# A change to a kernel

A Trainium2 kernel in raw Bass. Each change is traced through the code before it is run; then its result is given, and at the end why.

## The inputs

The reference program's inputs, by name, type and shape:

~~~text
L0_attn_x: float32 [8, 512, 128]
L0_attn_W1q: float32 [128, 128]
L0_attn_b1q: float32 [128]
L0_attn_W2q: float32 [128, 128]
L0_attn_b2q: float32 [128]
L0_attn_W1k: float32 [128, 128]
L0_attn_b1k: float32 [128]
L0_attn_W2k: float32 [128, 128]
L0_attn_b2k: float32 [128]
L0_attn_W1v: float32 [128, 128]
L0_attn_b1v: float32 [128]
L0_attn_W2v: float32 [128, 128]
L0_attn_b2v: float32 [128]
L0_attn_ln_w: float32 [128]
L0_attn_ln_b: float32 [128]
L0_ffn_w_gate: float32 [352, 128]
L0_ffn_w_up: float32 [352, 128]
L0_ffn_w_down: float32 [128, 352]
L1_attn_Wq: float32 [128, 1024]
L1_attn_bq: float32 [1024]
L1_attn_Wk: float32 [128, 64]
L1_attn_bk: float32 [64]
L1_attn_Wv: float32 [128, 64]
L1_attn_bv: float32 [64]
L1_attn_Wo: float32 [1024, 128]
L1_attn_bo: float32 [128]
L1_ffn_Wg: float32 [128, 8]
L1_ffn_bg: float32 [8]
L1_ffn_W1: float32 [8, 128, 512]
L1_ffn_b1: float32 [8, 512]
L1_ffn_W2: float32 [8, 512, 128]
L1_ffn_b2: float32 [8, 128]
~~~

## The kernel

This version passes the check below. Parts that the changes do not touch are left out, as marked.

~~~python
from contextlib import ExitStack
import numpy as np
import concourse.bass as bass
from concourse import mybir
F32 = mybir.dt.float32
F32R = mybir.dt.float32r
U32 = mybir.dt.uint32
ALU = mybir.AluOpType
ACT = mybir.ActivationFunctionType
X = mybir.AxisListType.X
P = 128
EPS = 1e-5
BLOCK = 16
FP4_MAX = 6.0
MAGIC = 1.5 * 2.0 ** 23
class Ring:
    def __init__(self, banks, order):
        self.total, self.place = [0] * banks, {}
        for n, name in enumerate(order):
            assert name not in self.place, name
            self.place[name] = (n % banks, self.total[n % banks])
            self.total[n % banks] += 1
# ... lines 23 to 26 left out
        self.engine, self.semaphore, self.count = engine, semaphore, 0
# ... lines 28 to 32 left out
    def __init__(self, kind, r, k, g=None, t=None, m=None):
        self.kind, self.r, self.k, self.g, self.t, self.m = kind, r, k, g, t, m
def two_layers(nc, a, out):
    NB, S, D = a["L0_attn_x"].shape
    TT = S // P
    I0 = a["L0_ffn_w_gate"].shape[0]
    DK = a["L1_attn_Wk"].shape[1]
    H = a["L1_attn_Wq"].shape[1] // DK
# ... lines 41 to 47 left out
    SCALE1 = 1.0 / float(np.sqrt(DK))
    assert (D, DK, TT, HC, E) == (P, 64, 4, 4, 8) and H % 4 == 0
# ... lines 50 to 53 left out
    ROW = P + 1
# ... lines 55 to 57 left out
    BEHIND = 2
    LAG = 3
    WIDE = 6
    PARTS = 4
    HEADS = 6
# ... lines 63 to 66 left out
    OUTB = 2
    WT, XT, YT, YM, TO = 4, 2, 2, 3, 8
    INSERT = {15: 8, 23: 8, 31: 7}
    assert sum(INSERT.values()) == TILES
    FIRST_BEFORE = 45
    LAST_AFTER = ATT + 8
    DIRECT = 6
# ... lines 74 to 96 stand in the diff
    SCATTER_AT = [[3, 5, 7, 9], [17, 19, 21, 23]]
    LAST_SCATTER_AT = [[0, 0, 0, 0], [1, 1, 1, 1]]
    ZERO_AT = [25 + 2 * e for e in range(E)]
    steps = [Step("pre", -1, k) for k in range(FIRST_BEFORE, ATT)]
    g_of, tile_at, count, tile = {}, {}, 0, 0
    for r in range(NB):
        for k in range(ATT):
# ... lines 104 to 106 left out
            for _ in range(INSERT.get(k, 0) if r == NB - 1 else 0):
                tile_at[tile] = count // HC
                for m in range(HC):
                    steps.append(Step("ye", r, k, count, tile, m))
# ... lines 111 to 120 left out
        r, h = divmod(gh, H)
        return g_of[r, PAIR * (h // 2) + PAIR - 2 + h % 2]
    def pair_of(st):
        return st.r * (H // 2) + st.k // PAIR
    def added(pair):
        return pair < ADDED
    def on_sum(st):
# ... lines 128 to 134 stand in the diff
    def adds_before(pair, c):
        return (TT - 1) * pair + c
    def y_of(st):
        return HC * st.t + st.m
    def behind(st, by):
        return by_g.get(st.g - by) if st.g is not None else None
    def block_end(st):
        past = behind(st, BEHIND)
        return past if past is not None and past.kind == "o" and past.k % 4 == 3 else None
    def pair_end(st, after):
        past = behind(st, BEHIND + after)
        if past is None or past.kind != "o" or past.k % PAIR != PAIR - 1:
            return None
        return past.r * (H // 2) + past.k // PAIR
    def add_event(st):
        if st.kind != "o":
            return None
        for at_, c in ADD_AT.items():
            pair, s = divmod(ATT * st.r + st.k - at_, PAIR)
            if s == 0 and 0 <= pair and added(pair):
# ... lines 155 to 158 left out
    def tile_end(st):
        past = behind(st, LAG + 1)
        return past.t if past is not None and past.kind == "ye" and past.m == HC - 1 else None
# ... lines 162 to 167 left out
    def row_steps(st):
        if st.kind == "ye":
            return []
        return [(r, k) for r, k in ((st.r - 1, st.k + ATT), (st.r, st.k)) if 0 <= r and (k < ATT or r == NB - 1 or st.r > r)]
    def head_events(st):
        if st.kind not in ("pre", "o"):
# ... lines 174 to 176 left out
        here, total = gh // 2, H // 2 * NB
        if s == TT + 1 and 0 <= here + 1 < total:
            events.append(("mt", here + 1))
        if s % 2 == 0:
            pair, j = (here + 1, s // 2 + 2) if s < TT else (here + 2, s // 2 - 2)
            if 0 <= pair < total:
                events.append(("mx", pair, j))
        if s == QUERY_AT and 0 <= here + 2 < total:
# ... lines 185 to 187 left out
        if st.kind not in ("pre", "o") or st.k % PAIR != QUERY_AT + 1:
            return None
        pair = (H * st.r + 2 * (st.k // PAIR)) // 2 + 2
# ... lines 191 to 198 left out
    def norm_at(r):
        at_ = {p: k + (SUM_LATER if added(r * (H // 2) + p) else 0) for p, k in enumerate(NORM_AT)}
# ... lines 201 to 206 left out
        if st.kind not in ("pre", "o"):
# ... lines 208 to 211 left out
        if st.kind not in ("pre", "o") or st.r + 1 >= NB or st.k not in BEGIN_AT:
            return []
        return [(BEGIN_AT[st.k], st.r + 1)]
    def l0_uses(n, s):
        return {
            1: [("x0t", n)], 3: [("hq", n), ("hk", n), ("hv", n)], 5: [("qt", n), ("kt", n), ("v0", n)],
# ... lines 218 to 226 left out
    for st in steps:
# ... lines 228 to 231 left out
    for st in steps:
# ... lines 233 to 236 left out
        elif st.kind == "ye" and st.m == 0:
# ... lines 238 to 247 left out
    with ctx:
        def sb(name, shape, dt=F32):
            return ctx.enter_context(nc.sbuf_tensor(name, shape, dt))
        def sem(name):
            return ctx.enter_context(nc.semaphore(name))
        wq_h, wq_l = sb("wq_h", [P, H, DK], F32R), sb("wq_l", [P, H, DK], F32R)
        wk_h, wk_l = sb("wk_h", [P, 2, DK], F32R), sb("wk_l", [P, 2, DK], F32R)
        wvg_h, wvg_l = sb("wvg_h", [P, DK + E], F32R), sb("wvg_l", [P, DK + E], F32R)
# ... lines 256 to 260 left out
        b2v_row, lnw_row, lnb_row = sb("b2v_row", [P, P]), sb("lnw_row", [P, P]), sb("lnb_row", [P, P])
        bo_row = sb("bo_row", [P, P])
        bq, bk, bq_two = sb("bq", [P, H]), sb("bk", [P, 1]), sb("bq_two", [P, H // 2])
        bv_row, bg_row = sb("bv_row", [P, DK]), sb("bg_row", [P, E])
        ident, causal = sb("ident", [P, P]), sb("causal", [P, P])
        before, every = sb("before", [P, P]), sb("every", [P, P])
# ... lines 267 to 273 left out
        x0t, v0 = over("x0t", [P, S], 0), over("v0", [P, TT, P], 0)
# ... lines 275 to 291 left out
        k_hl, k_h1 = sb("k_hl", [P, 2, S], F32R), sb("k_h1", [P, 2, S], F32R)
        k_a, k_b = sb("k_a", [P, 2, S], F32R), sb("k_b", [P, 2, S], F32R)
        q_x = sb("q_x", [P, 2, S], F32R)
        v_w, ones = sb("v_w", [P, 2, TT, DK]), sb("ones", [P, TILE])
        wide = sb("wide", [P, WIDE, S])
# ... lines 297 to 299 left out
        total = nc.alloc_sbuf_tensor_at("total", [P, 2, 2, S], F32, offset=sum_at)
# ... lines 301 to 305 left out
        on = sb("on", [P, H // 4, S])
# ... lines 307 to 334 left out
        zeros = sb("zeros", [P, TT * ROW])
        bank = [ctx.enter_context(nc.psum_tensor(f"bank{i}", [P, S], F32)) for i in range(8)]
        ps_small, ps_first, ps_out = bank[0:SMALL], bank[4:6], bank[6:8]
        w_small, x_loaded = sem("w_small"), sem("x_loaded")
        w_q = [sem(f"w_q{i}") for i in range(2)]
        w_fp4, w_l0 = [sem(f"w_fp4_{i}") for i in range(3)], sem("w_l0")
        consts, ones_set = sem("consts"), sem("ones_set")
        split_h, split_l, bias_set = sem("split_h"), sem("split_l"), sem("bias_set")
        w_staged = [sem(f"w_staged{i}") for i in range(4)]
        expert_h, expert_l = sem("expert_h"), sem("expert_l")
        w_stored = [sem(f"w_stored{i}") for i in range(4)]
        small_full = [sem(f"small_full{i}") for i in range(SMALL)]
        small_free = [sem(f"small_free{i}") for i in range(SMALL)]
        first_full, wide_full = sem("first_full"), sem("wide_full")
        lo_done, second_done = sem("lo_done"), sem("second_done")
# ... lines 350 to 356 stand in the diff
        inverted, inverse_stored = sem("inverted"), sem("inverse_stored")
        inv_loaded = [sem(f"inv_loaded{i}") for i in range(2)]
        normed = sem("normed")
        logits_ready, gate_exp, picked = sem("logits_ready"), sem("gate_exp"), sem("picked")
        routed, numbered, scattered = sem("routed"), sem("numbered"), sem("scattered")
        zeroed = [sem(f"zeroed{i}") for i in range(2)]
        table_set, tile_hi = sem("table_set"), sem("tile_hi")
        wt_loaded = [sem(f"wt_loaded{i}") for i in range(WT)]
        xm_loaded = [sem(f"xm_loaded{i}") for i in range(XT)]
        to_set, y_scattered = sem("to_set"), [sem(f"y_scattered{i}") for i in range(TO)]
        yab_loaded = [sem(f"yab_loaded{i}") for i in range(NB)]
        resident, out_ready, stored = sem("resident"), sem("out_ready"), sem("stored")
# ... lines 369 to 375 stand in the diff
        stage_vg = raw[:, 2, DK:2 * DK + E]
        stage_gate, stage_up = wide[:, 0, 0:IC * P], wide[:, 1, 0:IC * P]
        stage_down = on[:, 0, 0:I0]
        fp4_stages = [(stage_gate, IC * NBD), (stage_up, IC * NBD), (stage_down, NBI)]
        def read_out(eng, name):
            i, n = ring.at(name)
# ... lines 382 to 393 left out
        def _(sp):
            def early(dst, src):
                sp.dma_start(dst, src).then_inc(w_l0, 16)
# ... lines 397 to 400 left out
            for n, (dst, src) in enumerate(((stage_gate, a["L0_ffn_w_gate"]), (stage_up, a["L0_ffn_w_up"]))):
                full = P * (IC - 1)
                sp.dma_start(dst[:, 0:full].rearrange("p (c k) -> p c k", c=IC - 1),
                             src[0:full, :].rearrange("(c p) k -> p c k", p=P)).then_inc(w_fp4[n], 16)
                sp.dma_start(dst[0:IW[-1], full:], src[full:, :]).then_inc(w_fp4[n], 16)
# ... lines 406 to 410 left out
            for t, w in ((b2v_row, "L0_attn_b2v"), (lnw_row, "L0_attn_ln_w"), (lnb_row, "L0_attn_ln_b")):
# ... lines 412 to 415 left out
            def stage_expert(j):
# ... lines 417 to 420 left out
                dst = stage[:, j % 4, :]
                sp.dma_start(dst.rearrange("p (c f) -> p c f", c=HC) if second else dst, src).then_inc(w_staged[j % 4], 16)
# ... lines 423 to 425 left out
            def load_inverse(pair):
                sp.wait_ge(normed, max(pair - 1, 0))
                for b in range(2):
                    sp.dma_start(inv[DK * b:DK * b + DK, pair % 2, :], scratch_r[2 * (pair % 2) + b].partition_broadcast(DK))\
                      .then_inc(inv_loaded[pair % 2], 16)
            def sums_and_inverses(r, k):
                for p in range(H // 2):
# ... lines 433 to 436 left out
                    later = SUM_LATER if added(pair) else 0
                    if k == PAIR * p + 12 + later:
# ... lines 439 to 442 left out
                        if added(pair):
# ... lines 444 to 448 left out
                    if k == PAIR * p + 12 + later and p % 2 == 1:
# ... lines 450 to 452 left out
                        if added(pair):
# ... lines 454 to 464 left out
            def copy_queries(pair):
                sp.wait_ge(qx_done, pair + 1)
                for b in range(2):
                    gh, here = 2 * pair + b, slice(DK * b, DK * b + DK)
                    if gh >= HEADS:
                        sp.wait_ge(first_full, last_step(gh - HEADS) + 1)
                    for half in range(2):
                        sp.dma_start(q_hh[DK * half:DK * half + DK, gh % HEADS, :].bitcast(F32), q_x[here, pair % 2, :].bitcast(F32))\
# ... lines 473 to 501 left out
            for st in steps:
# ... lines 503 to 516 left out
                if st.kind in ("o", "ye") and st.r == NB - 1:
# ... lines 518 to 520 left out
                    if st.kind == "o" and st.k in WEIGHTS_AT:
                        load_tile_weights(WEIGHTS_AT.index(st.k))
                    if st.kind == "o" and st.k == ROWS_AT:
# ... lines 524 to 541 left out
        def _(pool):
            pool.memset(power[:], -0.5).then_inc(consts, 1)
# ... lines 544 to 550 left out
            pool.affine_select(out=ident[:], in_=ident[:], compare_op=ALU.not_equal, fill=1.0, base=0,
                               pattern=[[-1, P]], channel_multiplier=1).then_inc(consts, 1)
            pool.affine_select(out=causal[:], in_=causal[:], compare_op=ALU.is_ge, fill=0.0, base=0,
                               pattern=[[1, P]], channel_multiplier=-1).then_inc(consts, 1)
            pool.affine_select(out=earlier[:], in_=earlier[:], compare_op=ALU.is_gt, fill=0.0, base=0,
                               pattern=[[1, E], [-1, E]], channel_multiplier=0).then_inc(consts, 1)
            pool.affine_select(out=before[:], in_=before[:], compare_op=ALU.is_gt, fill=0.0, base=0,
                               pattern=[[1, P]], channel_multiplier=-1).then_inc(consts, 1)
            pool.wait_ge(consts, 5)
            roots = [0]
            def root():
                roots[0] += 1
                pool.wait_ge(var_set, roots[0])
                pool.tensor_tensor(rs[:, 1, :], rs[:, 0, :], power[:], ALU.pow).then_inc(root_set, 1)
            root()
            pool.memset(every[:], 1.0).then_inc(consts, 1)
            pool.memset(ones[:], 1.0)
            pool.iota(tile_no[:], [[1, TILES]], 0, 0, allow_small_or_imprecise_dtypes=True).then_inc(consts, 1)
# ... lines 569 to 577 stand in the diff
            pool.tensor_tensor(wvg_l[:], stage_vg, wvg_h[:].bitcast(F32), ALU.subtract)
            for n in range(2):
                pool.wait_ge(split_h, n + 2)
# ... lines 581 to 586 stand in the diff
            def scatter(n, b, i):
                if i == 0:
                    if n or b:
                        pool.wait_ge(scattered, (2 * n + b) * TT * 16)
                    pool.iota(xr[:, :, P], [[2 * P, TT]], 1 + 2 * S * n + b, 2, allow_small_or_imprecise_dtypes=True)\
                        .then_inc(numbered, 1)
                    pool.wait_ge(numbered, 2 * n + b + 1)
# ... lines 594 to 596 left out
                pool.indirect_dma_start(x_rows, bass.IndirectOffsetOnAxis(ap=slot_u[:, b, i:i + 1], axis=0),
                                        xr[:, i, :], None).then_inc(scattered, 16)
            def split_expert(j):
                e, second = divmod(j, 2)
                pool.wait_ge(expert_h, j + 1)
                hi, lo = (w_t[:, e % WT, 2 * second + d, :] for d in range(2))
                pool.tensor_tensor(lo, stage[:, j % 4, :], hi.bitcast(F32), ALU.subtract).then_inc(expert_l, 1)
# ... lines 604 to 612 stand in the diff
                pool.dma_start(total[:, pair % 2], wide[:, i:i + 2, :], accum_op=ALU.add).then_inc(add_done, 16)
            root()
            root()
            pool.wait_ge(consts, N_CONSTS)
            pool.dma_start(x_rows[E * ZONE:, :].rearrange("(p i) c -> p (i c)", p=P), zeros[:]).then_inc(zeroed[0], 16)
            for n in range(2):
                for e in range(E):
                    zero(n, e)
            root()
            for st in steps:
# ... lines 623 to 626 left out
                if add_event(st) is not None:
                    add(*add_event(st))
# ... lines 629 to 648 left out
        def _(act):
            def small(dst, src):
                act.dma_start(dst, src).then_inc(w_small, 16)
# ... lines 652 to 658 left out
            small(bk[:], a["L1_attn_bk"])
# ... lines 660 to 662 left out
            def l0(n, s):
                if s == 2:
                    drain(("x0t", n), lambda ps: act.activation(x0t[:], ps[:], ACT.Identity))
                if s == 4:
                    for j, name in enumerate(("hq", "hk", "hv")):
                        drain((name, n), lambda ps: act.activation(hid0[:, j, :], ps[:], ACT.Gelu, bias=b0[:, j:j + 1]))
                if s == 6:
                    for j, name in enumerate(("qt", "kt")):
                        drain((name, n), lambda ps: act.activation(qk0[:, j, :], ps[:], ACT.Identity,
                                                                   bias=b0[:, 3 + j:4 + j]))
                if s == 8:
                    for j in range(TT - 1):
                        ps, _ = filled(act, ("s0", n, j))
                        act.activation(s0t[:, j, P * (j + 1):], ps[:, P * (j + 1):], ACT.Identity, scale=SCALE0)\
                           .then_inc(s0_spread, 1)
                if s == 10:
                    drain(("o0", n), lambda ps: act.activation(v0[:], ps[:].rearrange("p (i d) -> p i d", i=TT),
                                                               ACT.Identity))
                if s == 14:
                    drain(("xqt", n), lambda ps: act.activation(xqt[:], ps[:], ACT.Identity))
# ... lines 683 to 685 left out
                if s in (20, 22, 24, 26):
# ... lines 687 to 690 left out
                    def out_of(ps):
                        act.activation(hqt[:, i % 2, 0:IC - 1, :],
                                       ps[:, 0:(IC - 1) * P].rearrange("p (c t) -> p c t", c=IC - 1), ACT.Identity)
                        return act.activation(hqt[0:last, i % 2, IC - 1, :], ps[0:last, (IC - 1) * P:IC * P],
                                              ACT.Identity)
                    drain(("ht", n, i), out_of)
            def round_q(pair):
# ... lines 698 to 702 left out
                act.activation(q_x[:, pair % 2, :], ps[:], ACT.Identity, bias=bq_two[:, p:p + 1]).then_inc(qx_done, 1)
            def copy_m(pair):
                ps, free = filled(act, ("mt", pair))
                act.wait_ge(m_loaded[pair % 2], pair // 2 * 16)
                act.activation(mrow[:, pair % 2, :], ps[0:2 * TT, 0:P], ACT.Identity).then_inc(free, 1)
            def store_m(pair):
                read_out(act, ("mt", pair))
                at_ = (2 * pair) % HEADS
                act.dma_start(q_lm[DK:DK + 1, at_:at_ + 2, :].bitcast(F32), mrow[:, pair % 2, :].bitcast(F32))\
                   .then_inc(m_loaded[pair % 2], 16)
            def begin(use, n):
                if use == "xt":
                    ps, _ = filled(act, ("xt", n))
# ... lines 716 to 725 stand in the diff
                    if n < 2:
                        w, src = (wg0, wu0)[n][:, P * c:P * c + IW[c]], ps[:, 0:IW[c]]
                    else:
                        w, src = wd0[0:IW[c], c, :], ps[0:IW[c], 0:P]
                    act.activation(w, src, ACT.Identity).then_inc(free, 1)
            def split_expert(j):
                e, second = divmod(j, 2)
# ... lines 733 to 735 left out
                act.activation(w_t[:, e % WT, 2 * second, :], stage[:, j % 4, :], ACT.Identity).then_inc(expert_h, 1)
            for s in range(L0_SLOTS):
                if s == 4:
                    act.wait_ge(w_l0, N_EARLY * 16)
# ... lines 740 to 742 left out
                if s == 8:
                    act.wait_ge(w_small, N_SMALL * 16)
                    for b in range(2):
                        rows = slice(DK * b, DK * b + DK)
                        act.activation(bq_two[rows, :], bq[rows, b:H:2], ACT.Identity).then_inc(bias_set, 1)
                    for wk in copies(wk_h):
                        act.activation(wk, stage_k, ACT.Identity)
                    act.activation(wvg_h[:], stage_vg, ACT.Identity).then_inc(split_h, 1)
                    for n in range(2):
                        act.wait_ge(w_q[n], 16)
                        src = raw[:, n, :].rearrange("p (h d) -> p h d", d=DK)
                        act.activation(wq_h[:, 8 * n:8 * n + 8], src, ACT.Identity).then_inc(split_h, 1)
            act.wait_ge(split_l, 2)
            act.wait_ge(bias_set, 2)
            act.wait_ge(consts, N_CONSTS)
            for st in steps:
                if st.kind in ("o", "ye"):
                    act.wait_ge(first_full, st.g + 1)
# ... lines 761 to 774 stand in the diff
                        if st.m == 0:
                            act.wait_ge(wt_loaded[st.t % WT], 48 * (st.t // WT + 1))
                        for dst in (part_h[:, y_of(st) % PARTS, :], wide[:, wide_at[st.g], :]):
                            ins = act.activation(dst, ps, ACT.Gelu_apprx_tanh, bias=b_t[:, st.t % WT, st.m:st.m + 1])
                        ins.then_inc(wide_full, 1)
                for event in head_events(st):
# ... lines 781 to 785 left out
                    if event[0] == "mt":
                        store_m(event[1])
                for _, n, s in l0_events(st):
                    l0(n, s)
                for use, n in begin_events(st):
                    begin(use, n)
# ... lines 792 to 798 stand in the diff
                    act.activation(raw[:, pair % RAW, :], ps_out[0][:], ACT.Identity).then_inc(out_free[0], 1)
                pair = pair_end(st, 4)
                if pair is not None and added(pair):
# ... lines 802 to 808 stand in the diff
                    act.activation(sraw[:, pair % 2, :], ps_out[1][:], ACT.Identity).then_inc(out_free[1], 1)
                if st.kind == "o" and st.r == 0 and st.k in SPLIT_STEPS:
                    split_expert(SPLIT_STEPS.index(st.k))
        @block.vector
        def _(dve):
            link = Links(dve, dve_link)
            roots = [0]
            def fp4(src, dst, blocks, last, tags=(None, None, None)):
                n = blocks * BLOCK
                v = lambda t: t.rearrange("p (b k) -> p b k", k=BLOCK)
                wide_ = lambda t: t.unsqueeze(2).to_broadcast([P, blocks, BLOCK])
                peak, scale, inverse = qs[:, 0, 0:blocks], qs[:, 1, 0:blocks], qs[:, 2, 0:blocks]
                link(dve.tensor_reduce(peak, v(src), X, ALU.max, apply_absolute_value=True))
                link(dve.tensor_scalar(scale, peak, 1.0 / FP4_MAX, 1e-12, ALU.mult, ALU.max))
                link(dve.reciprocal(inverse, scale))
                link(dve.tensor_scalar(inverse, inverse, 1.0 - 2.0 ** -22, None, ALU.mult))
                if tags[0] is not None:
                    yield tags[0]
                link(dve.tensor_tensor(v(t1[:, 0:n]), v(src), wide_(inverse), ALU.mult))
# ... lines 828 to 831 left out
                link(dve.tensor_scalar(t2[:, 0:n], t2[:, 0:n], 1.0, 1.5 * 2.0 ** 22, ALU.max, ALU.mult))
                link(dve.tensor_tensor(t1[:, 0:n], t1[:, 0:n], t2[:, 0:n], ALU.add))
# ... lines 834 to 836 left out
                last(dve.tensor_tensor(v(dst), v(t1[:, 0:n]), wide_(scale), ALU.mult))
            def norm(dst, src, last, tag):
                for i in range(TT):
                    ins = dve.bn_stats(stats[:, i, :], src[:, i, :])
                link(ins)
                for i in range(TT):
                    ins = dve.bn_aggr(mv[:, i, :], stats[:, i, :])
                link(ins)
                yield tag
                var, root, half = rs[:, 0, :], rs[:, 1, :], rs[:, 2, :]
                dve.tensor_scalar(var, mv[:, :, 1], EPS, None, ALU.add).then_inc(var_set, 1)
# ... lines 848 to 850 left out
                link(dve.scalar_tensor_tensor(half, root, -0.5, root, ALU.mult, ALU.mult))
                link(dve.tensor_tensor(half, half, var, ALU.mult))
                link(dve.scalar_tensor_tensor(root, half, 1.5, root, ALU.add, ALU.mult))
                yield tag
                for i in range(TT):
                    ins = dve.tensor_scalar(dst[:, i, :], src[:, i, :], mv[:, i, 0:1], rs[:, 1, i:i + 1],
                                            ALU.subtract, ALU.mult)
                last(ins)
            def full(name):
                return filled(dve, name)
            def l0(n):
                def wide_(t):
                    return t[:].unsqueeze(1).to_broadcast([P, TT, P])
                yield 0
                dve.wait_ge(x_loaded, (n + 1) * 16)
                yield from norm(xn, xin, lambda ins: ins.then_inc(x0_done, 1), 0)
                yield 2
                dve.wait_ge(x0_done, n + 1)
                quantise = fp4(xn[:].rearrange("p i d -> p (i d)"), xq[:], TT * NBD,
                               lambda ins: ins.then_inc(xq_done, 1), (2, 4, 8))
                yield next(quantise)
                yield next(quantise)
                last_product = next(quantise)
                yield 6
                ps, free = full(("v0", n))
                dve.tensor_tensor(v0[:], ps[:].rearrange("p (i d) -> p i d", i=TT), wide_(b2v_row), ALU.add)\
# ... lines 877 to 883 stand in the diff
                        dve.wait_ge(s0_spread, (TT - 1) * n + j + 1)
                    dve.scalar_tensor_tensor(s0t[:, j, P * j:P * j + P], ps[:, P * j:P * j + P],
                                             SCALE0, causal[:], ALU.mult, ALU.mult).then_inc(free, 1)
                yield last_product
                for _ in quantise:
                    pass
                def down(i):
                    ps, free = full(("dn", n, i))
                    x = xres[:, n, i, :] if i == TT - 1 else xin[:, i, :]
                    dve.tensor_tensor(x, x, ps[:, 0:P], ALU.add).then_inc(free, 1)
                def attended(tag):
# ... lines 895 to 902 stand in the diff
                    if i == 0:
                        read_out(dve, ("g0", n, TT - 1))
                    if i >= 2:
                        down(i - 2)
                    ps, free = full(("u0", n, i))
                    dve.tensor_tensor(sg[:, i, :], sg[:, i, :], ps[:, 0:I0], ALU.mult).then_inc(free, 1)
                    read_out(dve, ("u0", n, i))
                    yield from fp4(sg[:, i, :], sg[:, i, :], NBI, lambda ins: ins.then_inc(hq_done, 1), (s, s, None))
# ... lines 911 to 918 stand in the diff
                read_out(dve, ("dn", n, TT - 2))
                link(dve.tensor_tensor(xres[:, n, :, :], xin[:], v0[:], ALU.add))
                yield 28
                down(TT - 1)
                read_out(dve, ("dn", n, TT - 1))
                if n:
                    dve.wait_ge(scattered, 2 * TT * n * 16)
                yield from norm(xr[:, :, 0:P], xres[:, n, :, :], lambda ins: ins.then_inc(x1_done, 1), 28)
            def lo_q(pair):
                ps, free = full(("q", pair))
                dve.wait_ge(qx_done, pair + 1)
                for b in range(2):
                    gh, rows = 2 * pair + b, slice(DK * b, DK * b + DK)
# ... lines 932 to 934 left out
                    ins = dve.scalar_tensor_tensor(q_lm[0:DK, gh % HEADS, :], ps[rows, :], bq[rows, h:h + 1],
                                                   q_x[rows, pair % 2, :].bitcast(F32), ALU.add, ALU.subtract)
                ins.then_inc(free, 1)
# ... lines 938 to 943 left out
            def begin(use, n):
                i = n % 2
                if use == "xt":
                    dve.wait_ge(xh_done, n + 1)
                    ps, free = full(("xt", n))
                    dve.tensor_tensor(x_l[:], ps[:], x_h[:].bitcast(F32), ALU.subtract).then_inc(free, 1)
                if use == "k":
                    dve.wait_ge(k_rounded, n + 1)
                    ps, free = full(("k", n))
                    dve.scalar_tensor_tensor(k_hl[DK:, i, :], ps[DK:, :], bk[DK:, 0:1],
                                             k_hl[DK:, i, :].bitcast(F32), ALU.add, ALU.subtract).then_inc(free, 1)
                if use == "vg":
                    ps, free = full(("vg", n))
                    both = ps[:, 0:TT * (DK + E)].rearrange("p (i d) -> p i d", i=TT)
                    dve.tensor_tensor(v_w[:, i, :, 0:DK], both[:, :, 0:DK],
                                      bv_row[:].unsqueeze(1).to_broadcast([P, TT, DK]), ALU.add)
                    dve.tensor_tensor(gp[:], both[:, :, DK:], bg_row[:].unsqueeze(1).to_broadcast([P, TT, E]), ALU.add)\
# ... lines 961 to 964 left out
            def gates(n):
                dve.wait_ge(gate_exp, n + 1)
                link(dve.tensor_reduce(gs[:, 1, :], gp[:], X, ALU.add))
                link(dve.reciprocal(gs[:, 2, :], gs[:, 1, :]))
                link(dve.tensor_tensor(gp[:], gp[:], over_e(gs[:, 2, :]), ALU.mult))
# ... lines 970 to 978 left out
                link(dve.tensor_tensor(flat, flat, earlier[:].rearrange("p j o -> p (j o)").unsqueeze(1)
                                       .to_broadcast([P, TT, E * E]), ALU.mult))
                link(dve.tensor_tensor(gcmp[:], gcmp[:], geq[:], ALU.add))
                chosen = picked_t[:].rearrange("p i e -> p (i e)")
                link(dve.tensor_reduce(chosen, gcmp[:], X, ALU.add))
                link(dve.scalar_tensor_tensor(gsel[:].rearrange("p i e -> p (i e)"), chosen, 1.5,
                                              gp[:].rearrange("p i e -> p (i e)"), ALU.is_lt, ALU.mult))
                dve.tensor_scalar(chosen, chosen, 1.5, None, ALU.is_lt).then_inc(picked, 1)
                yield
                link(dve.tensor_reduce(gs[:, 3, :], gsel[:], X, ALU.add))
                link(dve.tensor_scalar(gs[:, 3, :], gs[:, 3, :], 1e-8, None, ALU.add))
                link(dve.reciprocal(gs[:, 3, :], gs[:, 3, :]))
                link(dve.tensor_tensor(gsel[:], gsel[:], over_e(gs[:, 3, :]), ALU.mult))
            def slots(n):
                ps, free = full(("rk", n))
                for i in range(TT):
                    at_ = n * TT + i
                    link(dve.tensor_tensor(ahead[:, at_ + 1, :], ahead[:, at_, :],
                                           ps[:, TT * E + E * i:TT * E + E * i + E], ALU.add))
                dve.tensor_tensor(slot[:], ahead[:, n * TT:n * TT + TT, :],
                                  ps[:, 0:TT * E].rearrange("p (i e) -> p i e", i=TT), ALU.add).then_inc(free, 1)
# ... lines 1000 to 1004 left out
                dve.tensor_tensor(slot_b[:], slot[:], picked_t[:], ALU.mult)
                link(dve.scalar_tensor_tensor(slot_a[:], slot[:], -far, picked_t[:], ALU.add, ALU.mult))
                dve.tensor_reduce(slot_f[:, 1, :], slot_b[:], X, ALU.max)
                link(dve.tensor_reduce(slot_f[:, 0, :], slot_a[:], X, ALU.min))
                link(dve.tensor_scalar(slot_f[:, 0, :], slot_f[:, 0, :], far, None, ALU.add))
# ... lines 1010 to 1014 left out
                for b in range(2):
                    last = dve.tensor_tensor(geqs[:, b], geqs[:, b], gsel[:], ALU.mult)
                link(last)
                for b in range(2):
                    last = dve.tensor_reduce(gate[:, n, b, :], geqs[:, b], X, ALU.add)
                link(last)
            def table():
                nt, half = tb_nt[:, 0, :], tb_nt[:, 1, :]
                link(dve.tensor_tensor(nt, ahead[0:1, NB * TT, :], zone_at[0:1, :], ALU.subtract))
                link(dve.tensor_scalar(nt, nt, 1.0 / S, 0.5 - 0.5 / S, ALU.mult, ALU.add))
                link(dve.tensor_scalar(nt, nt, MAGIC, None, ALU.add))
                link(dve.tensor_scalar(nt, nt, MAGIC, None, ALU.subtract))
                yield
                link(dve.tensor_tensor(tb_sq[:], earlier[0:1], nt.unsqueeze(1).to_broadcast([1, E, E]), ALU.mult))
                link(dve.tensor_reduce(tb_cum[:], tb_sq[:], X, ALU.add))
                link(dve.tensor_tensor(tb_cum[:], tb_cum[:], nt, ALU.add))
# ... lines 1031 to 1034 left out
                dve.tensor_reduce(tb_f[:, 1, :], passed, X, ALU.add)
                link(dve.tensor_tensor(skipped, passed, nt.unsqueeze(1).to_broadcast([1, TILES, E]), ALU.mult))
                link(dve.tensor_reduce(tb_f[:, 0, :], skipped, X, ALU.add))
                yield
                link(dve.tensor_tensor(tb_f[:, 0, :], tile_no[:], tb_f[:, 0, :], ALU.subtract))
                link(dve.tensor_scalar(tb_f[:, 0, :], tb_f[:, 0, :], float(S), None, ALU.mult))
                link(dve.scalar_tensor_tensor(tb_f[:, 0, :], tb_f[:, 1, :], float(ZONE), tb_f[:, 0, :], ALU.mult, ALU.add))
                link(dve.tensor_scalar(tb_f[:, 0, :], tb_f[:, 0, :], float(E * ZONE), None, ALU.min))
                link(dve.tensor_scalar(tb_f[:, 1, :], tb_f[:, 1, :], float(E - 1), None, ALU.min))
                link(dve.tensor_scalar(tb_f[:, 2, :], tb_f[:, 1, :], float(HC), None, ALU.mult))
                dve.tensor_copy(tb_u[:], tb_f[:]).then_inc(table_set, 1)
            def tile_in(t):
# ... lines 1047 to 1054 left out
                link(dve.scalar_tensor_tensor(to_f[:], target, 0.0, spare[:, t, :], ALU.is_equal, ALU.mult))
                dve.tensor_tensor(to_u[:, t % TO, :], to_f[:], target, ALU.add).then_inc(to_set, 1)
# ... lines 1057 to 1061 left out
            def tile_out(t):
                dve.wait_ge(second_done, HC * tile_at[t] + HC)
                if t >= YT:
                    filled(dve, ("ty", t - YT))
                dve.tensor_scalar(y_t[:, t % YT, :], ps_out[t % OUTB][:], b_t[:, t % WT, HC:HC + 1], None, ALU.add)\
# ... lines 1067 to 1073 left out
            def combine(n, b):
# ... lines 1075 to 1079 left out
                for i in range(TT):
                    last = dve.scalar_tensor_tensor(xres[:, n, i, :], yab[:, n, i, b, :], gate[:, n, b, i:i + 1],
                                                    xres[:, n, i, :], ALU.mult, ALU.add)
# ... lines 1083 to 1088 left out
            def row_end(r, k):
                for half in range(3):
                    if wo_at(r, half) is not None and k == wo_at(r, half) + 1:
# ... lines 1092 to 1096 left out
                        ins = dve.tensor_tensor(xres[:, r, :, :], xres[:, r, :, :],
                                                ps[:].rearrange("p (i d) -> p i d", i=TT), ALU.add)
                        ins.then_inc(free, 1)
                if k == BO_AT:
                    read_out(dve, ("wo", r, 0))
                    keep(dve.tensor_tensor(xres[:, r, :, :], xres[:, r, :, :],
                                           bo_row[:].unsqueeze(1).to_broadcast([P, TT, P]), ALU.add))
                for p in range(1, H // 2, 2):
                    pair = r * (H // 2) + p
                    if k == PAIR * p + 16 + (SUM_LATER if added(pair) else 0) and not direct(pair):
                        dve.wait_ge(sums_loaded, 16 * (pair // 2 + 1))
                        if not added(pair):
                            link(dve.tensor_tensor(sums[:, 0, :], sums[:, 0, :], sums[:, 1, :], ALU.add))
                        dve.reciprocal(sums[:, 0, :], sums[:, 0, :]).then_inc(inverted, 1)
                for p, at_ in norm_at(r).items():
                    if k == at_:
# ... lines 1113 to 1122 left out
                        dve.tensor_tensor(on[:, p % (H // 4), :], raw[:, pair % RAW, :], inverse, ALU.mult).then_inc(normed, 1)
            def invert(pair):
                dve.wait_ge(second_done, last_step(2 * pair + 1) + 1)
                dve.reciprocal(inv_d[:, pair % (H // 2) - DIRECT, :], ps_out[1][:]).then_inc(out_free[1], 1)
            for i in range(2):
                link(dve.memset(k_h1[DK:DK + 1, i, :].bitcast(F32), 1.0))
            cuts = l0(0)
            tag = next(cuts)
            for s in range(L0_SLOTS):
                while tag == s:
                    tag = next(cuts, None)
                for n in {0: (0, 1), 8: (2,)}.get(s, ()):
                    src, blocks = fp4_stages[n]
                    dve.wait_ge(w_fp4[n], (2, 2, 1)[n] * 16)
                    for _ in fp4(src, src, blocks, lambda ins: ins.then_inc(wq_done, 1)):
# ... lines 1138 to 1143 left out
            for st in steps:
# ... lines 1145 to 1155 left out
                if st.kind == "ye":
                    y = y_of(st)
                    dve.wait_ge(wide_full, st.g + 1)
                    dve.tensor_tensor(part_l[:, y % PARTS, :], wide[:, wide_at[st.g], :],
# ... lines 1160 to 1162 left out
                pair = pair_end(st, 1)
# ... lines 1164 to 1183 left out
        def _(pe):
# ... lines 1185 to 1197 left out
            def l0(n, s):
# ... lines 1199 to 1205 left out
                if s == 5:
# ... lines 1207 to 1216 left out
                    into(("v0", n), values)
# ... lines 1218 to 1222 left out
                if s == 9:
                    read_out(pe, ("s0", n, TT - 1))
                    def attend(ps):
                        for i in range(TT):
                            for j in range(i + 1):
                                last = pe.matmul(ps[:, P * i:P * i + P], s0t[:, j, P * i:P * i + P], v0[:, j, :],
# ... lines 1229 to 1263 left out
                n, h = divmod(2 * pair, H)
                if h == 0:
                    read_out(pe, ("xt", n))
                into(("q", pair), lambda ps: three(ps[:], twice(wq_h[:, h:h + 2]), twice(wq_l[:, h:h + 2]),
                                                   x_h[:], x_l[:]))
            def scores_for_maximum(pair, j):
# ... lines 1270 to 1275 stand in the diff
                                                                       start=True, stop=True))
            def turn_maxima(pair):
                read_out(pe, ("mx", 2 * pair + 1, TT - 1))
                into(("mt", pair), lambda ps: pe.transpose(ps[0:2 * TT, 0:P], mneg[:, pair % 2, :], ident[:]))
            def by_token(n, w_h, w_l, cols):
                def fill(ps):
# ... lines 1282 to 1286 left out
            def begin(use, n):
# ... lines 1288 to 1293 left out
                if use == "vg":
                    into(("vg", n), by_token(n, wvg_h, wvg_l, DK + E))
# ... lines 1296 to 1302 left out
            def first(st):
                if st.g:
                    pe.wait_ge(wide_full, st.g - 1)
                ps = ps_first[st.g % 2][:]
                if st.kind == "o":
# ... lines 1308 to 1315 left out
                    pe.matmul(ps, k_hl[:, n, t], q_hh[:, gh % HEADS, :], start=True, stop=False)
                    last = pe.matmul(ps, k_h1[0:DK + 1, n, t], q_lm[0:DK + 1, gh % HEADS, :], start=False, stop=True)
# ... lines 1318 to 1329 left out
            def sum_of_added(pair):
                free_bank(("ps", pair))
                pe.wait_ge(add_done, adds_before(pair, TT - 1) * 16)
                for b in range(2):
                    for h in range(2):
                        rows, cols = slice(DK * b + TILE * h, DK * b + TILE * h + TILE), slice(S // 2 * h, S // 2 * h + S // 2)
                        last = pe.matmul(ps_out[1][rows, 0:S // 2], ones[:], total[:, pair % 2, b, cols], start=True, stop=True)
                last.then_inc(summed, 1)
            def values(st):
                n, half = st.r % 2, st.k % PAIR // TT
                pair = pair_of(st)
                if half == 0:
                    if pair and added(pair - 1):
                        sum_of_added(pair - 1)
                    free_bank(("pv", pair))
                    if st.k == TT - 1:
                        read_out(pe, ("vg", st.r))
# ... lines 1347 to 1353 stand in the diff
                            rows = slice(DK * b + TILE * d, DK * b + TILE * d + TILE)
                            last = pe.matmul(ps_out[0][rows, :], v_w[:, n, c, TILE * d:TILE * d + TILE], weights_of(c, b),
                                             start=(c == 0), stop=(c == TT - 1))
                        if added(pair):
                            last.then_inc(second_done, 1)
                if added(pair):
# ... lines 1360 to 1362 left out
                for c in range(2 * half, 2 * half + 2):
                    for b in range(2):
                        if direct(pair):
                            for d in range(2):
                                rows = slice(DK * b + TILE * d, DK * b + TILE * d + TILE)
                                last = pe.matmul(ps_out[1][rows, :], ones[:], weights_of(c, b), start=(c == 0), stop=(c == TT - 1))
                        else:
                            rows = slice(DK * b + TILE * (c % 2), DK * b + TILE * (c % 2) + TILE)
                            last = pe.matmul(ps_out[1][rows, :], ones[:], weights_of(c, b), start=(half == 0), stop=(half == 1))
                        last.then_inc(second_done, 1)
            def second(st):
# ... lines 1374 to 1379 left out
                three(ps_out[b][:], w_t[:, st.t % WT, 2, f], w_t[:, st.t % WT, 3, f],
                      part_h[:, y % PARTS, :], part_l[:, y % PARTS, :], start=(st.m == 0), stop=(st.m == HC - 1))\
                    .then_inc(second_done, 1)
# ... lines 1383 to 1408 left out
            pe.wait_ge(consts, 1)
            for s in range(L0_SLOTS):
                if s == 3:
                    pe.wait_ge(w_l0, N_EARLY * 16)
# ... lines 1413 to 1415 left out
            pe.wait_ge(w_small, N_SMALL * 16)
            pe.wait_ge(split_l, 2)
            pe.wait_ge(consts, N_CONSTS)
            for st in steps:
                if st.kind in ("o", "ye"):
# ... lines 1421 to 1434 left out
                past = behind(st, LAG)
                if past is not None and past.kind == "ye":
                    second(past)
# ... lines 1438 to 1442 left out
def kernel(**inputs):
# ... lines 1444 to 1450 left out
    bk = laid["L1_attn_bk"].reshape(64, 1)
    laid["L1_attn_bk"] = _np.concatenate([bk, bk], 0)
# ... lines 1453 to 1464 left out
~~~

## The check

Each version is built for the chip and then run in the instruction-level simulator with its race detector on. The run must end, and the outputs must be finite and agree with the reference within bounds. A version can fail by a data race, a semaphore race, a deadlock, NaN or inf, wrong values, a read of memory that it has not written, or a refusal by the build. The simulator fills memory that was never written with NaN and refuses most reads of bytes that still belong to an earlier tile.

## Change 1, to the kernel above

~~~diff
--- before.py
+++ after.py
@@ -74,23 +74,23 @@
     LAST_NORM_AT = {6: ATT, 7: ATT + 3}
     LAST_WO_AT = [None, ATT, ATT + 4]
     ADDED = (NB - 1) * (H // 2) - 2
-    ADD_AT = {6: 1, 8: 2, 10: 3}
+    ADD_AT = {4: 1, 6: 2, 8: 3}
     SUM_LATER = 2
     WO_AT = [ATT - 10, ATT + 20]
     BO_AT = ATT - 8
     NORM_AT = [2 * PAIR * (p // 2) + 29 + 2 * (p % 2) for p in range(H // 2)]
     L0_AT = {1: -8, 2: -7, 3: -5, 4: -5, 5: -3, 6: -2, 7: -1, 8: -1, 9: 1, 10: 1, 13: 2, 14: 3, 15: 4, 16: 4,
-             17: 8, 19: 16, 20: 17, 21: 24, 22: 25, 23: 32, 24: 33, 25: 38, 26: 39, 27: 41}
+             17: 8, 19: 16, 20: 17, 21: 24, 22: 25, 23: 33, 24: 34, 25: 38, 26: 39, 27: 41}
     L0_SLOTS = 29
     L0_DVE = [-14, -13, -11, -10, -7, -6, -4, -2, 0, 0, 9, 10, 13, 17, 18, 21, 25, 26, 29, 30, 30, 32, 32,
-              33, 34, 37, 38, 39, 40, 42, 42, 44, 44]
+              34, 35, 37, 38, 39, 40, 42, 42, 44, 44]
     X_LOAD_AT = 45
     BEGIN_AT = {46: "xt", 48: "k", 50: "vg", 58: "rk"}
     GATE_EXP_AT = 51
     GATE_CUTS = [52, 53, 55, 56]
     SLOT_CUTS = [59, 60, 61]
     TABLE_CUTS = [61, 62, 62, 63]
-    ROWS_AT, WEIGHTS_AT = 6, [1, 5, 10, 13]
+    ROWS_AT, WEIGHTS_AT = 6, [1, 4, 8, 11]
     COMBINE_AT = [46 + 2 * n for n in range(NB)]
     SPLIT_STEPS = [6 + 3 * j for j in range(2 * E)]
     ROOT_AT = [30, 42, 51]
@@ -128,7 +128,7 @@
         return st.kind == "o" and added(pair_of(st)) and head_at(st.k)[1] == 0
     wide_at, wide_before, users = {}, {}, [None] * WIDE
     for st in steps:
-        if st.kind in ("o", "ye") and not on_sum(st):
+        if st.kind in ("o", "ye"):
             i = len(wide_at) % WIDE
             wide_at[st.g], wide_before[st.g] = i, users[i]
             users[i] = st
@@ -350,7 +350,7 @@
         add_done, summed = sem("add_done"), sem("summed")
         out_free = [sem(f"out_free{i}") for i in range(OUTB)]
         s0_spread = sem("s0_spread")
-        k_rounded, xh_done, qx_done = sem("k_rounded"), sem("xh_done"), sem("qx_done")
+        k_first, k_rounded, k_copied, xh_done, qx_done = sem("k_first"), sem("k_rounded"), sem("k_copied"), sem("xh_done"), sem("qx_done")
         m_loaded = [sem(f"m_loaded{i}") for i in range(2)]
         q_copied = [sem(f"q_copied{i}") for i in range(2)]
         sums_stored, sums_loaded = [sem(f"sums_stored{i}") for i in range(2)], sem("sums_loaded")
@@ -369,7 +369,7 @@
         x1_done, x0_done, xq_done, hq_done = sem("x1_done"), sem("x0_done"), sem("xq_done"), sem("hq_done")
         wq_done, dve_link = sem("wq_done"), sem("dve_link")
         var_set, root_set = sem("var_set"), sem("root_set")
-        N_EARLY, N_SMALL, N_CONSTS = 14, 9, 13
+        N_EARLY, N_SMALL, N_TABLES, N_CONSTS = 14, 9, 10, 13
         def copies(w):
             return [w[..., d, :] for d in range(2)]
         stage_k, stage_v, stage_g = raw[:, 2, 0:DK], raw[:, 2, DK:2 * DK], raw[:, 2, 2 * DK:2 * DK + E]
@@ -569,9 +569,6 @@
             pool.iota(zone_at[:], [[ZONE, E]], 0, 0, allow_small_or_imprecise_dtypes=True).then_inc(consts, 1)
             pool.iota(ahead[:, 0, :], [[ZONE, E]], 0, 0, allow_small_or_imprecise_dtypes=True).then_inc(consts, 1)
             pool.iota(spare[:], [[S, TILES], [1, TT]], 1 + 2 * TOKENS, TT, allow_small_or_imprecise_dtypes=True).then_inc(consts, 1)
-            pool.memset(zeros[:], 0.0).then_inc(consts, 1)
-            pool.memset(k_a[:].bitcast(F32), 0.0).then_inc(consts, 1)
-            pool.memset(k_b[:].bitcast(F32), 0.0).then_inc(consts, 1)
             pool.wait_ge(split_h, 1)
             for hi, lo in zip(copies(wk_h), copies(wk_l)):
                 pool.tensor_tensor(lo, stage_k, hi.bitcast(F32), ALU.subtract)
@@ -581,6 +578,9 @@
                 src = raw[:, n, :].rearrange("p (h d) -> p h d", d=DK)
                 pool.tensor_tensor(wq_l[:, 8 * n:8 * n + 8], src, wq_h[:, 8 * n:8 * n + 8].bitcast(F32), ALU.subtract)\
                     .then_inc(split_l, 1)
+            pool.memset(zeros[:], 0.0).then_inc(consts, 1)
+            pool.memset(k_a[:].bitcast(F32), 0.0).then_inc(consts, 1)
+            pool.memset(k_b[:].bitcast(F32), 0.0).then_inc(consts, 1)
             def zero(n, e):
                 pool.dma_start(x_rows[ZONE * e + S * n:ZONE * e + S * (n + 1), :].rearrange("(p i) c -> p (i c)", p=P),
                                zeros[:]).then_inc(zeroed[n % 2], 16)
@@ -604,9 +604,7 @@
             def add(pair, c):
                 g = ATT * (pair // (H // 2)) + PAIR * (pair % (H // 2))
                 pool.wait_ge(wide_full, g + 2 * c + 2)
-                if c == 1:
-                    pool.wait_ge(second_done, g + 2)
-                else:
+                if c > 1:
                     pool.wait_ge(add_done, adds_before(pair, c - 1) * 16)
                 i = wide_at[g + 2 * c]
                 assert wide_at[g + 2 * c + 1] == i + 1
@@ -716,10 +714,11 @@
                     act.activation(x_h[:], ps[:], ACT.Identity).then_inc(xh_done, 1)
                 if use == "k":
                     ps, _ = filled(act, ("k", n))
-                    act.activation(k_hl[:, n % 2, :], ps[:], ACT.Identity, bias=bk[:, 0:1])
-                    act.activation(k_a[0:DK, n % 2, :], ps[0:DK, :], ACT.Identity, bias=bk[0:DK, 0:1])
-                    act.activation(k_b[DK:, n % 2, :], ps[DK:, :], ACT.Identity, bias=bk[DK:, 0:1])
-                    act.activation(k_h1[0:DK, n % 2, :], ps[0:DK, :], ACT.Identity, bias=bk[0:DK, 0:1]).then_inc(k_rounded, 1)
+                    act.activation(k_hl[:, n % 2, :], ps[:], ACT.Identity, bias=bk[:, 0:1]).then_inc(k_first, 1)
+                    act.wait_ge(k_first, n + 1)
+                    act.activation(k_b[DK:, n % 2, :], ps[DK:, :], ACT.Identity, bias=bk[DK:, 0:1]).then_inc(k_rounded, 1)
+                    act.activation(k_a[0:DK, n % 2, :], k_hl[0:DK, n % 2, :].bitcast(F32), ACT.Identity)
+                    act.activation(k_h1[0:DK, n % 2, :], k_hl[0:DK, n % 2, :].bitcast(F32), ACT.Identity).then_inc(k_copied, 1)
             def turned_weight(n):
                 for c in range(IC):
                     ps, free = filled(act, ("wt", n, c))
@@ -761,14 +760,16 @@
                     past = wide_before.get(st.g)
                     if past is not None:
                         act.wait_ge(second_done, past.g + 1)
-                        if past.kind == "o" and added(pair_of(past)):
+                        if past.kind == "o" and added(pair_of(past)) and not on_sum(past):
                             act.wait_ge(add_done, adds_before(pair_of(past), head_at(past.k)[1]) * 16)
-                    if on_sum(st) and pair_of(st) >= 2:
-                        act.wait_ge(summed, pair_of(st) - 1)
                     ps = ps_first[st.g % 2][:]
                     if st.kind == "o":
-                        dst = total[:, pair_of(st) % 2, st.k % 2, :] if on_sum(st) else wide[:, wide_at[st.g], :]
-                        act.activation(dst, ps, ACT.Exp, scale=SCALE1).then_inc(wide_full, 1)
+                        ins = act.activation(wide[:, wide_at[st.g], :], ps, ACT.Exp, scale=SCALE1)
+                        if on_sum(st):
+                            if pair_of(st) >= 2:
+                                act.wait_ge(summed, pair_of(st) - 1)
+                            ins = act.activation(total[:, pair_of(st) % 2, st.k % 2, :], ps, ACT.Exp, scale=SCALE1)
+                        ins.then_inc(wide_full, 1)
                     else:
                         if y_of(st) == 0:
                             act.wait_ge(summed, ADDED)
@@ -792,7 +793,7 @@
                 if st.kind in ("pre", "o") and st.k == GATE_EXP_AT and st.r + 1 < NB:
                     act.wait_ge(logits_ready, st.r + 2)
                     act.activation(gp[:], gp[:], ACT.Exp).then_inc(gate_exp, 1)
-                pair = pair_end(st, 1)
+                pair = pair_end(st, 0)
                 if pair is not None:
                     act.wait_ge(second_done, last_step(2 * pair + 1) + 1)
                     act.wait_ge(normed, max(pair - RAW + 1, 0))
@@ -802,7 +803,7 @@
                     act.wait_ge(summed, pair + 1)
                     act.wait_ge(sums_stored[pair % 2], 16 * (pair // 2))
                     act.activation(sraw[:, pair % 2, 0:S // 2], ps_out[1][:, 0:S // 2], ACT.Identity).then_inc(out_free[1], 1)
-                pair = pair_end(st, 2)
+                pair = pair_end(st, 1)
                 if pair is not None and not direct(pair) and not added(pair):
                     act.wait_ge(second_done, last_step(2 * pair + 1) + 1)
                     act.wait_ge(sums_stored[pair % 2], 16 * (pair // 2))
@@ -877,7 +878,7 @@
                    .then_inc(free, 1)
                 yield 8
                 if n == 0:
-                    dve.wait_ge(consts, N_CONSTS)
+                    dve.wait_ge(consts, N_TABLES)
                 for j in range(TT):
                     ps, free = full(("s0", n, j))
                     if j < TT - 1:
@@ -895,8 +896,12 @@
                     yield tag
                     read_out(dve, ("o0", n))
                     yield from norm(v0, v0, link, tag)
+                def scale_and_shift():
+                    link(dve.tensor_tensor(v0[:], v0[:], wide_(lnw_row), ALU.mult))
+                    link(dve.tensor_tensor(v0[:], v0[:], wide_(lnb_row), ALU.add))
                 if n == 0:
                     yield from attended(11)
+                    scale_and_shift()
                 for i in range(TT):
                     s = 18 + 2 * i
                     yield s
@@ -911,8 +916,8 @@
                     if i == 2 and n > 0:
                         yield from attended(s)
                 yield 24
-                link(dve.tensor_tensor(v0[:], v0[:], wide_(lnw_row), ALU.mult))
-                link(dve.tensor_tensor(v0[:], v0[:], wide_(lnb_row), ALU.add))
+                if n:
+                    scale_and_shift()
                 yield 26
                 down(TT - 2)
                 yield 26
@@ -1270,6 +1275,7 @@
                 n = 2 * pair // H
                 if 2 * pair % H == 0 and j == 0:
                     read_out(pe, ("k", n))
+                    pe.wait_ge(k_copied, n + 1)
                 pe.wait_ge(qx_done, pair + 1)
                 for b, keys in enumerate((k_a, k_b)):
                     into(("mx", 2 * pair + b, j), lambda ps: pe.matmul(ps[:], q_x[:, pair % 2, P * j:P * j + P], keys[:, n % 2, :],
@@ -1347,7 +1353,7 @@
                 pe.wait_ge(wide_full, st.g + 1)
                 def weights_of(c, b):
                     g = st.g - 3 + 2 * (c % 2) + b
-                    return total[:, pair % 2, b, :] if added(pair) and c == 0 else wide[:, wide_at[g], :]
+                    return wide[:, wide_at[g], :]
                 for c in range(2 * half, 2 * half + 2):
                     for b in range(2):
                         for d in range(2):
~~~

### Trace

1. Hunks in order.
 - Schedule constants: `ADD_AT` is two steps earlier; some `L0_AT`, `L0_DVE` and `WEIGHTS_AT` entries move.
 - Ring `wide`: `on_sum` steps now take a slot too.
 - New semaphores `k_first` and `k_copied`; new constant `N_TABLES` = 10.
 - Pool: memsets of `zeros`, `k_a`, `k_b` move behind the weight splits.
 - `add`: c == 1 loses `pool.wait_ge(second_done, g + 2)`.
 - ACT: `begin("k")` copies from `k_hl`; an `on_sum` step writes both `wide` and `total`; two PSUM drains come one step earlier.
 - DVE: waits `N_TABLES`; scale-and-shift of `v0` moves up for n == 0.
 - PE: waits `k_copied`; `weights_of` always reads `wide`.

2. Does the ring of six close? Step g takes slot g % 6. ACT step 6 waits `second_done` ≥ 1. PE runs `values` for steps 0..3 two steps behind, at its step 5. ACT step 9 needs `second_done` ≥ 4, also from that block; step 10 needs 5, from the block 4..7 run at PE step 9. Of `wide_full`, PE step 9 needs only ≥ 8. One increment per (c, b) under `if added(pair): last.then_inc(second_done, 1)` keeps one count per step. No cycle here. The assertion `wide_at[g + 2 * c + 1] == i + 1` holds, since slots start even and six is even.

3. Are `wide` slots 0 and 1 free at the first steps, being `stage_gate` and `stage_up`? ACT drains the transposed weights with `filled(act, ("wt", n, c))`, so PE had read the stages once those waits were met. The call sites are left out, but the L0 phase stands before the step loop. No fault is visible.

4. An `on_sum` step: the first activation writes `wide`, then `act.wait_ge(summed, pair_of(st) - 1)`, then one writes `total`, and the second increments `wide_full`. The PSUM bank st.g % 2 is rewritten by PE only after `wide_full` ≥ st.g' - 1, which follows the second read. For pair p the value p-1 is produced by `sum_of_added(p-2)`, issued at PE step g-3. It is reached in time.

5. `begin("k")`: `k_hl` is written, `k_first` reaches n+1, and ACT waits for that before reading `k_hl[0:DK]`. DVE starts at `k_rounded`, after ACT's last PSUM read, and rewrites only `k_hl[DK:]`; ACT reads rows 0:DK. PE waits `k_copied` ≥ n+1 before reading `k_a`, and the later `k_h1` reads follow on the same queue. Closed.

6. `N_TABLES`: three of the thirteen `consts` increments now come last, so 10 stands for the earlier ones. Pool's splits wait `split_h` from ACT slot 8; ACT's wait for `N_CONSTS` comes after those slots. The zeroing DMAs still follow `pool.wait_ge(consts, N_CONSTS)`. Closed.

7. Scale-and-shift for n == 0 follows the linked normalisation of `v0` in `attended(11)` and precedes the `xres` add. The wait that covers `lnw_row` is left out; nothing printed contradicts it. The earlier drains wait `second_done`, which PE's `values` supplies, at the same step for the `raw` drain and one step before the `sraw` drain; the value of `RAW` is left out.

8. Now `add`. What did the removed wait order? Let pair p start at g and pair p+1 at g' = g+8. Each add increments `add_done` by 16. In the old text add(p+1, 1) waited `second_done` ≥ g'+2. PE's `values` for pair p+1 issues `sum_of_added(p)` first, and that does `pe.wait_ge(add_done, adds_before(pair, TT - 1) * 16)`, i.e. (3p+3)·16. So the removed wait also proved add(p, 3) complete. Is there another proof in the new text?

9. New waits with numbers, p = 0, g = 0, g' = 8. add(0,3) is at Pool step 8: `wide_full` ≥ 8, `add_done` ≥ 32; it then issues a DMA taking the count from 32 to 48. add(1,1) is at Pool step 12: it waits only `wide_full` ≥ 8+2+2 = 12, which means ACT steps 0..11 are done. Those steps wait for adds through the ring: step 8 has past 2 (16), step 9 past 3 (16), step 10 past 4 (32), step 11 past 5 (32). Step 12, past 6, is the first that waits 48. Step 12 is not covered by `wide_full` ≥ 12.

10. Could other waits supply it? `summed` ≥ 1 at ACT is reached through `pair_end(st, 4)`, step 7+6 = 13, too late. The on_sum wait at step 8 for pair 1 does not apply (`pair_of(st) >= 2`); for later p it names only pair p-1. `pair_end(st, 0)` at step 9 waits `second_done` ≥ 8, from pair 0's values, which precede `sum_of_added(0)`. That sum is issued only at PE step 13. Pool's remaining per-step lines are partly left out, but the printed ones give no wait on `add_done` for c == 1.

11. Consequence. add(0,3) and add(1,1) can be in flight together, both incrementing `add_done`. PE's wait for 48 in `sum_of_added(0)` and ACT's wait for 48 at step 12 can be met by some of one DMA's increments and some of the other's. The Trainium skill's DMA page says a semaphore counts up to 16 engines that finish independently, that two DMAs in flight sharing one semaphore can pass the wait early, and that the same queue gives no completion order. Both being on Pool's queue does not close it.

12. Is it also a data race? add(0,3) reads `wide` slots 0 and 1 (steps 6, 7) and writes `total[:, 0]`; add(1,1) writes `total[:, 1]`, so the two DMAs do not overlap. The reader `sum_of_added(0)` is guarded only by the ambiguous count, so stale sums would follow from the semaphore fault. The ambiguity in the wait is the primary fault and recurs for every added pair.

13. Weighing: ring, key copies, constants and drains close on printed lines or show no fault. The lost order between the last add of a pair and the first of the next does not close, and it leaves waits that different increments can meet. The forecast is a semaphore race on `add_done`; the doubt lies in left-out Pool lines and in how the simulator orders one queue's DMAs.

Verdict before the run: it fails with a semaphore race (chance of passing: 24 in 100).

### Result

The version failed with a semaphore race.

~~~text
SemaphoreRace: Pool (I-2435) increments semaphore 135:add_done from 48 to 64 and is not ordered after Activation (I-3748)'s wait for it >= 48, which can be met by Pool (I-2428) (incremented it to 48) and also by this update: on hardware the wait may pass after either.
~~~

## Trying a fix

Steps 8 to 11 found it: Pool's I-2428 is `add(0, 3)`, taking `add_done` to 48, and I-2435 is `add(1, 1)`, taking it to 64. The repair must order the second after the first; waiting in `add` for c == 1 also covers PE's wait in `sum_of_added`.

~~~diff
--- before.py
+++ after.py
@@ -605,6 +605,5 @@
                 g = ATT * (pair // (H // 2)) + PAIR * (pair % (H // 2))
                 pool.wait_ge(wide_full, g + 2 * c + 2)
-                if c > 1:
-                    pool.wait_ge(add_done, adds_before(pair, c - 1) * 16)
+                pool.wait_ge(add_done, adds_before(pair, c - 1) * 16)
                 i = wide_at[g + 2 * c]
                 assert wide_at[g + 2 * c + 1] == i + 1
~~~

For c == 1 the wait is for `adds_before(pair, 0) * 16`, that is 48 times the pair, so every add follows the one before it and each wait on `add_done` counts finished increments only. Pair 0 waits for 0, which holds at once. No deadlock arises: the awaited DMA was issued earlier on the same queue. `second_done` need not return, as PE no longer reads `total` in `weights_of`. The remaining risk is a second fault in the moved schedule steps or earlier drains. Chance of passing: 83 in 100.

The patched version passed the check.

The patched version passed, so the fault is cured on that one line; it was not run on a chip. It gives up the overlap of a pair's last add with the next pair's first, and leaves the other hunks standing. "The repair must order the second after the first" is too strong: an `add_done` for each pair parity, used in `add`, `sum_of_added` and the ACT wait, would keep the counts apart too.

## Why change 1 failed

The rule that decides: where DMAs make the increments, as here, one that a wait did not count is safe only when ordered after the wait or after the increments the wait counted. Behind it stands the rule of the Trainium skill's DMA page that step 11 cites.

Before the change, `pool.wait_ge(second_done, g + 2)` protected these lines. For pair 1 it waited for 10, which only pair 1's own `values` reaches, after `sum_of_added(0)`.

On hardware ACT could overwrite `wide` slot 0 while add(0,3) still reads it (not run).

The trace in hindsight. The forecast was right, and by the real cause. Steps 8 and 9 decided it, and their numbers recount.

Step 10's "it names only pair p-1" holds in the numbering of step 8, where that wait stands in pair p+1 and is `summed` ≥ p; step 4 counts the same wait from its own pair, so there it names pair p-2. Its conclusion stands.

The result settles the doubt about left-out Pool lines: nothing there orders the two adds. Step 12 named stale sums but missed the ACT overwrite of slot 0. Both hang on waits for the same count of 48, PE's and ACT's, so the patched version has neither. Step 12's "recurs for every added pair" is false for the last added pair, after which no add increments `add_done`. Steps 3 and 7 leaned on left-out lines and said so.

To carry over. When a wait is removed because its data hazard is gone, check whether it also kept two DMAs that increment one semaphore from being in flight together while some wait counts only the first, especially where one group's last DMA meets the next group's first.
